# A change to a kernel

A Trainium2 kernel in Tile for eight cores. Each change is traced through the code before it is run; then its result is given, and at the end why.

## The inputs

From the reference program:

~~~python
kernel_name = 'mk_seq_postln_d1_jaxref_r8_a663a2'
~~~

The reference program's inputs, by name, type and shape, before any split over the cores:

~~~text
L0_attn_x: bfloat16 [1, 2048, 256]
L0_attn_Wq: bfloat16 [256, 256]
L0_attn_Wkv_down: bfloat16 [256, 64]
L0_attn_Wk_up: bfloat16 [64, 256]
L0_attn_Wv_up: bfloat16 [64, 256]
L0_ffn_gate_w: bfloat16 [16, 256]
L0_ffn_w1: bfloat16 [16, 176, 256]
L0_ffn_w2: bfloat16 [16, 256, 176]
L0_ffn_w3: bfloat16 [16, 176, 256]
L0_ffn_sw1: bfloat16 [352, 256]
L0_ffn_sw2: bfloat16 [256, 352]
L0_ffn_sw3: bfloat16 [352, 256]
~~~

## The kernel

This version passes the check below. Lines that stand in the diff are not repeated here, as marked.

~~~python
import numpy as np
import ml_dtypes
import concourse.bass as bass
import concourse.tile as tile
from concourse import mybir
BF = mybir.dt.bfloat16
F32 = mybir.dt.float32
FR = mybir.dt.float32r
U32 = mybir.dt.uint32
ACT = mybir.ActivationFunctionType
ALU = mybir.AluOpType
ALL = [list(range(8))]
AXES = ("core_a", "core_b", "hbm")
SHIFT = 80.0
def input_shard_spec():
    return {
        "L0_attn_Wq": (None, AXES),
        "L0_attn_Wk_up": (None, AXES),
        "L0_attn_Wv_up": (None, AXES),
        "L0_ffn_w1": (AXES, None, None),
        "L0_ffn_w2": (AXES, None, None),
        "L0_ffn_w3": (AXES, None, None),
        "L0_ffn_sw1": (AXES, None),
        "L0_ffn_sw2": (None, AXES),
        "L0_ffn_sw3": (AXES, None),
    }
def _rope_table():
    freqs = 1.0 / 10000.0 ** (np.arange(0, 12, 2, dtype=np.float32) / 12)
    emb = np.arange(2048, dtype=np.float32)[:, None] * freqs[None, :].astype(np.float32)
    c, s = np.cos(emb), np.sin(emb)
    t = np.zeros((2048, 32), np.float32)
    t[:, :4] = 1.0
    t[:, 4:16:2] = c
    t[:, 5:16:2] = c
    t[:, 18:24] = -s
# ... lines 36 to 73 stand in the diff
        nc.scalar.dma_start(out=wu[:, 0:32], in_=ins["L0_attn_Wk_up"][:, :])
        nc.scalar.dma_start(out=wu[:, 32:64], in_=ins["L0_attn_Wv_up"][:, :])
        wall = cp.tile([128, 2, 96], BF, name="wall")
# ... lines 77 to 109 stand in the diff
            nc.gpsimd.memset(t[:], 1.0)
            nc.gpsimd.affine_select(t[:], t[:], pattern=[[-1, 128]], compare_op=ALU.is_equal, fill=0.0, base=0, channel_multiplier=1)
        qk = cp.tile([128, 16, 4, 64], BF, name="qk")
        nc.gpsimd.memset(qk[:, :, :, 48:64], 0.0)
        nc.gpsimd.memset(qk[:, :, 0:2, 48:49], -SHIFT)
        nc.gpsimd.memset(qk[:, :, 2:4, 48:50], 1.0)
        va = cp.tile([128, 16, 98], FR, name="va")
        vz = cp.tile([128, 49], F32, name="vz")
        nc.gpsimd.memset(vz[:], 0.0)
        nc.gpsimd.memset(vz[:, 16:17], 1.0)
        for h in range(2):
            nc.gpsimd.tensor_copy(va[:, :, 49 * h + 16:49 * h + 49], vz[:, 16:49].unsqueeze(1).broadcast_to([128, 16, 33]))
        iota = cp.tile([128, 16], F32, name="iota")
        nc.gpsimd.iota(iota[:], pattern=[[1, 16]], base=0, channel_multiplier=0, allow_small_or_imprecise_dtypes=True)
        mhalf = cp.tile([128, 1], F32, name="mhalf")
# ... lines 125 to 163 stand in the diff
            tab = rope[:, js, :].unsqueeze(2)
# ... lines 165 to 248 stand in the diff
        w13 = cp.tile([128, 8, 2, 2, 396], BF, name="w13")
        w2T = cp.tile([128, 8, 3, 256], BF, name="w2T")
# ... lines 251 to 265 stand in the diff
                    nc.tensor.transpose(pw[:, c, 128 * h:128 * h + 128], w2n[:, h, 128 * c:128 * c + 128], idb[:])
# ... lines 267 to 272 stand in the diff
            nc.vector.tensor_copy(gT[:], pg[:])
            with tc.collective(replica_groups=ALL, shared_outs=[w13[:], w2T[:], w2L[:]], sems=1) as cc:
                (recv,) = cc.sems
                inc = cc.remote_dma_broadcast_einops(w13[:].rearrange("p r a h c -> p r (a h c)"), s13[:].rearrange("p a h c -> p (a h c)"), remote_sem=recv, repeat="R p f -> S p R f")
                inc += cc.remote_dma_broadcast_einops(w2T[:].rearrange("p r c d -> p r (c d)"), s2[:].rearrange("p c d -> p (c d)"), remote_sem=recv, repeat="R p f -> S p R f")
# ... lines 278 to 409 stand in the diff
~~~

## The check

Each version is built for the chip and then run in the instruction-level simulator with its race detector on. The run must end, and the outputs must be finite and agree with the reference within bounds. A version can fail by a data race, a semaphore race, a deadlock, NaN or inf, wrong values, a read of memory that it has not written, or a refusal by the build. The simulator fills memory that was never written with NaN and refuses most reads of bytes that still belong to an earlier tile. Tile gives a tile its slot at its first write; tiles of one tag take their slots in the order in which the code first writes them, while other ready work may be reordered; a deadlock over slots is found when the kernel is built.

## Change 1, to the kernel above

~~~diff
--- before.py
+++ after.py
@@ -36,38 +36,32 @@
     t[:, 26:32] = s
     return np.ascontiguousarray(t.reshape(16, 128, 32).transpose(1, 0, 2))
 def _selectors():
-    i = np.arange(384)
-    within = np.where(i < 176, 0, np.where(i < 352, 1, -1))
-    e = np.concatenate([np.where(within < 0, 16, 2 * r + within) for r in range(8)] + [np.full(96, 16)])
+    e = np.zeros((8, 3, 128), np.int64)
+    for r in range(8):
+        e[r, 0], e[r, 1] = 2 * r, 2 * r + 1
+        e[r, 2, 0:48], e[r, 2, 48:96], e[r, 2, 96:128] = 2 * r, 2 * r + 1, 16
+    e = e.reshape(-1)
     return (e[None, :] == np.arange(17)[:, None]).astype(ml_dtypes.bfloat16)
-def weave(main, side, every):
-    n = 0
-    alive = True
-    for _ in main:
-        n += 1
-        if alive and n % every == 0:
-            alive = next(side, "end") != "end"
-    for _ in side:
-        pass
 def kernel(tc, ins, outs):
     nc = tc.nc
     x = ins["L0_attn_x"]
-    out = outs[0]
-    pid = nc.sync.partition_id()
+    out = outs[0].rearrange("b s d -> (b s) d")
+    xf = x.rearrange("b s d -> (b s) d")
     rope_d = nc.inline_tensor(_rope_table(), name="ropetab")
     sel_d = nc.inline_tensor(_selectors(), name="seltab")
+    g_dram = nc.dram_tensor("g_dram", [2, 16, 128], BF)
     with (
         tc.sbuf_pool(name="const", bufs=1) as cp,
         tc.sbuf_pool(name="work", bufs=2) as wp,
-        tc.sbuf_pool(name="pbuf", bufs=6) as ppool,
+        tc.sbuf_pool(name="pbuf", bufs=8) as ppool,
         tc.psum_pool(name="ps_s", bufs=3) as ps_s,
         tc.psum_pool(name="ps_o", bufs=2) as ps_o,
         tc.psum_pool(name="ps_m", bufs=2) as ps_m,
         tc.psum_pool(name="ps_y", bufs=1) as ps_y,
+        tc.manual_schedule(engines={mybir.EngineType.PE, mybir.EngineType.Activation, mybir.EngineType.SP}),
     ):
-        x_sb = cp.tile([128, 16, 256], BF, name="x_sb")
-        xv = x.rearrange("b (t p) d -> p (b t) d", p=128)
-        nc.sync.dma_start(out=x_sb[:, 0:4, :], in_=xv[:, 0:4, :])
+        xT = cp.tile([128, 2, 2048], BF, name="xT")
+        nc.sync.dma_start_transpose(out=xT[:, :, 0:512], in_=xf[0:512, :])
         wd = cp.tile([128, 2, 64], BF, name="wd")
         nc.scalar.dma_start(out=wd[:], in_=ins["L0_attn_Wkv_down"].rearrange("(h p) l -> p h l", p=128))
         wu = cp.tile([64, 64], BF, name="wu")
@@ -77,33 +71,37 @@
         wlo = cp.tile([128, 2, 64], BF, name="wlo")
         nc.scalar.dma_start(out=wall[:, :, 0:32], in_=ins["L0_attn_Wq"].rearrange("(h p) c -> p h c", p=128))
         rope = cp.tile([128, 16, 32], F32, name="rope")
-        nc.sync.dma_start(out=rope[:], in_=rope_d[:, :, :])
-        for j in range(1, 4):
-            nc.sync.dma_start(out=x_sb[:, 4 * j:4 * j + 4, :], in_=xv[:, 4 * j:4 * j + 4, :])
+        nc.scalar.dma_start(out=rope[:, 0:4, :], in_=rope_d[:, 0:4, :])
+        nc.sync.dma_start_transpose(out=xT[:, :, 512:1024], in_=xf[512:1024, :])
+        nc.scalar.dma_start(out=rope[:, 4:16, :], in_=rope_d[:, 4:16, :])
+        for j in (2, 3):
+            nc.sync.dma_start_transpose(out=xT[:, :, 512 * j:512 * j + 512], in_=xf[512 * j:512 * j + 512, :])
         nat = {}
         for nm, snm in (("w1", "sw1"), ("w3", "sw3")):
             t = cp.tile([128, 3, 256], BF, name=nm + "n")
             tl = cp.tile([12, 256], BF, name=nm + "l")
-            flat = ins["L0_ffn_" + nm].rearrange("e i d -> (e i) d")
+            w = ins["L0_ffn_" + nm]
             sh = ins["L0_ffn_" + snm]
-            nc.sync.dma_start(out=t[:, 0:2, :], in_=flat[0:256, :].rearrange("(c p) d -> p c d", p=128))
-            nc.sync.dma_start(out=t[0:96, 2, :], in_=flat[256:352, :])
+            nc.sync.dma_start(out=t[:, 0:2, :], in_=w[:, 0:128, :].rearrange("e p d -> p e d"))
+            nc.sync.dma_start(out=t[0:48, 2, :], in_=w[0, 128:176, :])
+            nc.sync.dma_start(out=t[48:96, 2, :], in_=w[1, 128:176, :])
             nc.sync.dma_start(out=t[96:128, 2, :], in_=sh[0:32, :])
             nc.sync.dma_start(out=tl[:], in_=sh[32:44, :])
             nat[nm] = (t, tl)
         w2n = cp.tile([128, 2, 396], BF, name="w2n")
         for h in range(2):
-            nc.sync.dma_start(
-                out=w2n[:, h, 0:352].rearrange("p (e i) -> p e i", e=2),
-                in_=ins["L0_ffn_w2"][:, 128 * h:128 * h + 128, :].rearrange("e p i -> p e i"),
-            )
+            src = ins["L0_ffn_w2"][:, 128 * h:128 * h + 128, :].rearrange("e p i -> p e i")
+            nc.sync.dma_start(out=w2n[:, h, 0:256].rearrange("p (e i) -> p e i", e=2), in_=src[:, :, 0:128])
+            nc.sync.dma_start(out=w2n[:, h, 256:352].rearrange("p (e i) -> p e i", e=2), in_=src[:, :, 128:176])
         nc.sync.dma_start(out=w2n[:, :, 352:396], in_=ins["L0_ffn_sw2"].rearrange("(h p) i -> p h i", p=128))
         gw = cp.tile([16, 256], BF, name="gw")
         nc.sync.dma_start(out=gw[:], in_=ins["L0_ffn_gate_w"][:, :])
-        sel = cp.tile([128, 3168], BF, name="sel")
-        xo = cp.tile([128, 2, 256], BF, name="xo")
-        xov = x.rearrange("b (h r p) d -> (b r) p h d", h=2, r=8)
-        nc.sync.dma_start(out=xo[:], in_=xov[bass.ds(pid, 1)].rearrange("o p h d -> (o p) h d"))
+        pid = nc.sync.partition_id()
+        xo = [cp.tile([n, 256], BF, name=f"xo{i}") for i, n in enumerate((128, 64, 64))]
+        for t, (t0, n) in zip(xo, ((0, 128), (1024, 64), (1536, 64))):
+            v = xf[t0:t0 + 8 * n, :].rearrange("(r p) d -> r p d", r=8)
+            nc.sync.dma_start(out=t[:], in_=v[bass.ds(pid, 1)].rearrange("o p d -> (o p) d"))
+        sel = cp.tile([128, 3072], BF, name="sel")
         idb = cp.tile([128, 128], BF, name="idb")
         idf = cp.tile([128, 128], F32, name="idf")
         for t in (idb, idf):
@@ -125,39 +123,32 @@
         nc.gpsimd.memset(mhalf[:], -0.5)
         nc.gpsimd.memset(sel[:], 0.0)
         nc.sync.dma_start(out=sel[0:17, :], in_=sel_d[:, :])
-        gts = []
-        for hf in range(2):
-            gt = cp.tile([128, 128], BF, name=f"gt{hf}")
-            nc.gpsimd.memset(gt[:], 0.0)
-            gts.append(gt)
-        pd = ps_m.tile([64, 256], BF, name="pd", tag="m")
-        for h in range(2):
-            nc.tensor.transpose(pd[:, 128 * h:128 * h + 128], wd[:, h, :], idb[:])
-        wdT = cp.tile([64, 256], BF, name="wdT")
-        nc.vector.tensor_copy(wdT[:], pd[:])
-        pf = ps_m.tile([128, 2, 64], F32, name="pf", tag="m")
-        for h in range(2):
-            nc.tensor.matmul(pf[:, h, :], wdT[:, 128 * h:128 * h + 128], wu[:], start=True, stop=True)
-        nc.vector.tensor_copy(wall[:, :, 32:96], pf[:])
-        nc.vector.tensor_tensor(wlo[:], pf[:], wall[:, :, 32:96], ALU.subtract)
+        gt = cp.tile([128, 64], BF, name="gt")
+        nc.gpsimd.memset(gt[:], 0.0)
+        gb = [cp.tile([128, 8, 3, n], BF, name=f"gb{i}") for i, n in enumerate((128, 64, 64))]
+        for i in range(2):
+            nc.gpsimd.memset(gb[i][96:128, :, 2, :], 0.5)
+        def fold_weights():
+            pd = ps_m.tile([64, 256], BF, name="pd", tag="m")
+            for h in range(2):
+                nc.tensor.transpose(pd[:, 128 * h:128 * h + 128], wd[:, h, :], idb[:])
+            wdT = cp.tile([64, 256], BF, name="wdT")
+            nc.vector.tensor_copy(wdT[:], pd[:])
+            pf = ps_m.tile([128, 2, 64], F32, name="pf", tag="m")
+            for h in range(2):
+                nc.tensor.matmul(pf[:, h, :], wdT[:, 128 * h:128 * h + 128], wu[:], start=True, stop=True)
+            nc.vector.tensor_copy(wall[:, :, 32:96], pf[:])
+            nc.vector.tensor_tensor(wlo[:], pf[:], wall[:, :, 32:96], ALU.subtract)
         qT = cp.tile([128, 2048], BF, name="qT")
         kT = cp.tile([128, 2048], BF, name="kT")
-        def prep(j):
+        def qkv(j):
             js = slice(4 * j, 4 * j + 4)
-            xT = wp.tile([128, 2, 512], BF, name="xT")
-            pt = ps_m.tile([128, 2, 512], BF, name="pt", tag="m")
-            for i in range(4):
-                for h in range(2):
-                    nc.tensor.transpose(pt[:, h, 128 * i:128 * i + 128], x_sb[:, 4 * j + i, 128 * h:128 * h + 128], idb[:])
-            nc.vector.tensor_copy(xT[:], pt[:])
-            yield
             pq = ps_m.tile([128, 4, 96], F32, name="pq", tag="m")
             for i in range(4):
                 for h in range(2):
-                    xt = xT[:, h, 128 * i:128 * i + 128]
+                    xt = xT[:, h, 512 * j + 128 * i:512 * j + 128 * i + 128]
                     nc.tensor.matmul(pq[:, i, :], xt, wall[:, h, :], start=h == 0, stop=False)
                     nc.tensor.matmul(pq[:, i, 32:96], xt, wlo[:, h, :], start=False, stop=h == 1)
-            nc.scalar.copy(va[:, js, :].rearrange("p t (h c) -> p t h c", h=2)[:, :, :, 0:16], pq[:, :, 64:96].rearrange("p t (h c) -> p t h c", h=2))
             src = pq[:, :, 0:64].rearrange("p t (h c) -> p t h c", h=4)
             a = wp.tile([128, 4, 4, 16], F32, name="ra")
             b = wp.tile([128, 4, 4, 16], F32, name="rb")
@@ -165,84 +156,87 @@
             nc.vector.tensor_tensor(a[:], src, tab[:, :, :, 0:16].broadcast_to([128, 4, 4, 16]), ALU.mult)
             nc.vector.tensor_tensor(b[:, :, :, 0::2], src[:, :, :, 1::2], tab[:, :, :, 16:24].broadcast_to([128, 4, 4, 8]), ALU.mult)
             nc.vector.tensor_tensor(b[:, :, :, 1::2], src[:, :, :, 0::2], tab[:, :, :, 24:32].broadcast_to([128, 4, 4, 8]), ALU.mult)
+            nc.scalar.copy(va[:, js, :].rearrange("p t (h c) -> p t h c", h=2)[:, :, :, 0:16], pq[:, :, 64:96].rearrange("p t (h c) -> p t h c", h=2))
             nc.vector.tensor_tensor(a[:], a[:], b[:], ALU.add)
             nc.vector.tensor_copy(qk[:, js, :, 0:16], a[:])
             nc.vector.tensor_tensor(qk[:, js, 0:2, 16:32], a[:, :, 0:2, :], qk[:, js, 0:2, 0:16], ALU.subtract)
             nc.vector.tensor_tensor(qk[:, js, 2:4, 32:48], a[:, :, 2:4, :], qk[:, js, 2:4, 0:16], ALU.subtract)
             nc.vector.tensor_copy(qk[:, js, 0:2, 32:48], qk[:, js, 0:2, 0:16])
             nc.vector.tensor_copy(qk[:, js, 2:4, 16:32], qk[:, js, 2:4, 0:16])
-            yield
+        def qk_turn(j):
             pr = ps_m.tile([128, 2, 512], BF, name="pr", tag="m")
-            for s in range(2):
+            for s in (1, 0):
                 for i in range(4):
                     nc.tensor.transpose(pr[:, s, 128 * i:128 * i + 128], qk[:, 4 * j + i, 2 * s:2 * s + 2].rearrange("p h c -> p (h c)"), idb[:])
+            nc.vector.tensor_copy(kT[:, 512 * j:512 * j + 512], pr[:, 1, :])
             nc.vector.tensor_copy(qT[:, 512 * j:512 * j + 512], pr[:, 0, :])
-            nc.vector.tensor_copy(kT[:, 512 * j:512 * j + 512], pr[:, 1, :])
-            yield
-        o_send = [cp.tile([128, 8, 34], F32, name=f"o_send{h}") for h in range(2)]
-        o_recv = [cp.tile([128, 8, 34], F32, name=f"o_recv{h}") for h in range(2)]
-        def attend(j):
-            po = [ps_o.tile([49, 512], F32, name="po", tag="o") for _ in range(2)]
-            groups = [[(kb, 0, 512, 0)] for kb in range(4 * j + 1)]
-            groups.append([(4 * j + 1, 0, 384, 128), (4 * j + 3, 384, 128, 384)])
-            groups.append([(4 * j + 2, 0, 256, 256)])
-            count = [0, 0]
-            total = 2 * (4 * j + 4)
-            def scores(g):
+        o_send = [cp.tile([n, 8, 34], F32, name=f"o_send{i}") for i, n in enumerate((128, 64, 64))]
+        o_recv = [cp.tile([n, 8, 34], F32, name=f"o_recv{i}") for i, n in enumerate((128, 64, 64))]
+        class Block:
+            def __init__(self, j):
+                self.j = j
+                self.groups = [[(4 * j + 1, 0, 384, 128), (4 * j + 3, 384, 128, 384)], [(4 * j + 2, 0, 256, 256)]]
+                self.groups += [[(kb, 0, 512, 0)] for kb in range(4 * j, -1, -1)]
+                self.count = [0, 0]
+                self.total = 2 * (4 * j + 4)
+                self.po = None
+            def scores(self, g):
+                j = self.j
                 width = sum(s[2] for s in g)
-                ps = []
-                for h in range(2):
-                    s_ps = ps_s.tile([128, 512], F32, name="s_ps", tag="s")
-                    for kb, off, w, qo in g:
+                s_ps = [ps_s.tile([128, 512], F32, name="s_ps", tag="s") for _ in range(2)]
+                for kb, off, w, qo in g:
+                    for h in range(2):
                         nc.tensor.matmul(
-                            s_ps[:, off:off + w],
+                            s_ps[h][:, off:off + w],
                             kT[64 * h:64 * h + 50, 128 * kb:128 * kb + 128],
                             qT[64 * h:64 * h + 50, 512 * j + qo:512 * j + 512],
                             start=True, stop=True, tile_position=(64 * h, 0),
                         )
+                ps = []
+                for h in range(2):
                     p_sb = ppool.tile([128, 512], FR, name="p_sb", tag="p")
-                    nc.scalar.activation(p_sb[:, 0:width], s_ps[:, 0:width], ACT.Exp, scale=0.25)
+                    nc.scalar.activation(p_sb[:, 0:width], s_ps[h][:, 0:width], ACT.Exp, scale=0.25)
                     for kb, off, w, qo in g:
                         if kb >= 4 * j:
                             seg = p_sb[:, off:off + 128]
                             nc.gpsimd.affine_select(seg, seg, pattern=[[1, 128]], compare_op=ALU.is_ge, fill=0.0, base=0, channel_multiplier=-1)
                     ps.append(p_sb)
                 return ps
-            def values(g, ps):
+            def values(self, g, ps):
+                if self.po is None:
+                    self.po = [ps_o.tile([49, 512], F32, name="po", tag="o") for _ in range(2)]
                 for kb, off, w, qo in g:
                     for h in range(2):
                         for z in range(2):
                             nc.tensor.matmul(
-                                po[z][:, qo:512],
+                                self.po[z][:, qo:512],
                                 va[64 * z:64 * z + 64, kb, 17 * h:17 * h + 49],
                                 ps[h][64 * z:64 * z + 64, off:off + w],
-                                start=count[z] == 0, stop=count[z] == total - 1,
+                                start=self.count[z] == 0, stop=self.count[z] == self.total - 1,
                                 tile_position=(64 * z, 0), skip_group_check=True,
                             )
-                            count[z] += 1
-            prev = None
-            for g in groups:
-                ps = scores(g)
-                if prev is not None:
-                    values(*prev)
-                prev = (g, ps)
-                yield
-            values(*prev)
-            o_sb = wp.tile([49, 512], F32, name="o_sb")
-            nc.scalar.copy(o_sb[:], po[0][:])
-            nc.vector.tensor_tensor(o_sb[:], o_sb[:], po[1][:], ALU.add)
-            ot = ps_m.tile([128, 4, 64], F32, name="ot", tag="m")
-            for i in range(4):
-                nc.tensor.transpose(ot[:, i, 0:49], o_sb[:, 128 * i:128 * i + 128], idf[0:49, 0:49])
-            dst = o_send[j // 2][:, 4 * (j % 2):4 * (j % 2) + 4, :].rearrange("p s (h c) -> p s h c", h=2)
-            nc.vector.tensor_copy(dst[:, :, 0, :], ot[:, :, 0:17])
-            nc.vector.tensor_copy(dst[:, :, 1, :], ot[:, :, 32:49])
-            yield
-        def exchange(hf):
-            with tc.collective(replica_groups=ALL, shared_outs=[o_recv[hf][:]], sems=1) as cc:
+                            self.count[z] += 1
+            def evacuate(self):
+                self.oa = wp.tile([49, 512], F32, name="oa")
+                ob = wp.tile([49, 512], F32, name="ob")
+                nc.scalar.copy(self.oa[:], self.po[0][:])
+                nc.vector.tensor_copy(ob[:], self.po[1][:])
+                nc.vector.tensor_tensor(self.oa[:], self.oa[:], ob[:], ALU.add)
+            def turn(self):
+                j = self.j
+                n = 128 if j < 2 else 64
+                m = 512 // n
+                ot = ps_m.tile([n, m, 64], F32, name="ot", tag="m")
+                for i in range(m):
+                    nc.tensor.transpose(ot[:, i, 0:49], self.oa[:, n * i:n * i + n], idf[0:49, 0:49])
+                dst = o_send[max(j - 1, 0)][:, (4 * j if j < 2 else 0):(4 * j + 4 if j < 2 else 8), :].rearrange("p s (h c) -> p s h c", h=2)
+                src = ot[:].rearrange("p s (h c) -> p s h c", h=2)[:, :, :, 0:17]
+                nc.vector.tensor_copy(dst, src)
+        def exchange(i):
+            with tc.collective(replica_groups=ALL, shared_outs=[o_recv[i][:]], sems=1) as cc:
                 (recv,) = cc.sems
-                inc = cc.remote_dma_broadcast_einops(o_recv[hf][:], o_send[hf][:], remote_sem=recv, rearrange="R p S f -> S p R f")
-                cc.wait_inc(recv, inc, acquire=[o_recv[hf][:]])
+                inc = cc.remote_dma_broadcast_einops(o_recv[i][:], o_send[i][:], remote_sem=recv, rearrange="R p S f -> S p R f")
+                cc.wait_inc(recv, inc, acquire=[o_recv[i][:]])
         s13 = cp.tile([128, 2, 2, 396], BF, name="s13")
         s2 = cp.tile([128, 3, 256], BF, name="s2")
         s2l = cp.tile([12, 256], BF, name="s2l")
@@ -251,15 +245,15 @@
         w2L = cp.tile([96, 256], BF, name="w2L")
         gT = cp.tile([128, 2, 16], BF, name="gT")
         w13L = cp.tile([128, 2, 2, 8, 12], BF, name="w13L")
-        def prep_weights():
-            for k, nm in enumerate(("w1", "w3")):
-                t, tl = nat[nm]
-                pw = ps_m.tile([128, 2, 512], BF, name="pw", tag="m")
-                for h in range(2):
-                    for c in range(3):
-                        nc.tensor.transpose(pw[:, h, 128 * c:128 * c + 128], t[:, c, 128 * h:128 * h + 128], idb[:])
-                    nc.tensor.transpose(pw[:, h, 384:396], tl[:, 128 * h:128 * h + 128], idb[0:12, 0:12])
-                nc.vector.tensor_copy(s13[:, k], pw[:, :, 0:396])
+        def turn_w13(k):
+            t, tl = nat[("w1", "w3")[k]]
+            pw = ps_m.tile([128, 2, 512], BF, name="pw", tag="m")
+            for h in range(2):
+                for c in range(3):
+                    nc.tensor.transpose(pw[:, h, 128 * c:128 * c + 128], t[:, c, 128 * h:128 * h + 128], idb[:])
+                nc.tensor.transpose(pw[:, h, 384:396], tl[:, 128 * h:128 * h + 128], idb[0:12, 0:12])
+            nc.vector.tensor_copy(s13[:, k], pw[:, :, 0:396])
+        def turn_w2():
             pw = ps_m.tile([128, 4, 256], BF, name="pw2", tag="m")
             for h in range(2):
                 for c in range(3):
@@ -267,6 +261,7 @@
                 nc.tensor.transpose(pw[0:12, 3, 128 * h:128 * h + 128], w2n[:, h, 384:396], idb[:])
             nc.vector.tensor_copy(s2[:], pw[:, 0:3, :])
             nc.vector.tensor_copy(s2l[:], pw[0:12, 3, :])
+        def gather_weights():
             pg = ps_m.tile([128, 2, 16], BF, name="pg", tag="m")
             for h in range(2):
                 nc.tensor.transpose(pg[:, h, :], gw[:, 128 * h:128 * h + 128], idb[0:16, 0:16])
@@ -278,132 +273,260 @@
                 inc += cc.remote_dma_broadcast_einops(w2L[:], s2l[:], remote_sem=recv, repeat="R p f -> S (R p) f")
                 cc.wait_inc(recv, inc, acquire=[w13[:], w2T[:], w2L[:]])
             nc.gpsimd.tensor_copy(w13L[:], w13[:, :, :, :, 384:396].rearrange("p r k h c -> p k h r c"))
-        fin_s = [cp.tile([128, 256], BF, name=f"fin_s{h}") for h in range(2)]
-        fin_r = [cp.tile([128, 8, 256], BF, name=f"fin_r{h}") for h in range(2)]
-        def layernorm(dst, src):
+        def layernorm(dst, src, n):
             st = wp.tile([128, 6], F32, name="st")
-            nc.vector.bn_stats(st[:], src)
+            nc.vector.bn_stats(st[0:n], src)
             mv = wp.tile([128, 2], F32, name="mv")
-            nc.vector.bn_aggr(mv[:], st[:])
+            nc.vector.bn_aggr(mv[0:n], st[0:n])
             ve = wp.tile([128, 1], F32, name="ve")
-            nc.vector.tensor_scalar(ve[:], mv[:, 1:2], 1e-5, None, ALU.add)
+            nc.vector.tensor_scalar(ve[0:n], mv[0:n, 1:2], 1e-5, None, ALU.add)
             rs = wp.tile([128, 1], F32, name="rs")
-            nc.gpsimd.tensor_tensor(rs[:], ve[:], mhalf[:], ALU.pow)
-            nc.vector.tensor_scalar(dst, src, mv[:, 0:1], rs[:], ALU.subtract, ALU.mult)
-        def w13c(k, r, c, h):
-            return w13[:, r, k, h, 128 * c:128 * c + 128] if r < 8 else w13L[:, k, h].rearrange("p r c -> p (r c)")
-        chunks = [(r, c) for r in range(8) for c in range(3)] + [(8, 0)]
-        def moe(hf, silu):
-            half = 1.0 if silu else 0.5
-            o = o_recv[hf][:].rearrange("p r (h c) -> p r h c", h=2)
-            rl = wp.tile([128, 8, 2, 1], F32, name="rl")
-            nc.vector.reciprocal(rl[:], o[:, :, :, 16:17])
-            xr = wp.tile([128, 256], F32, name="xr")
-            nc.vector.tensor_tensor(xr[:].rearrange("p (r h c) -> p r h c", r=8, h=2), o[:, :, :, 0:16], rl[:].broadcast_to([128, 8, 2, 16]), ALU.mult)
-            nc.vector.tensor_tensor(xr[:], xr[:], xo[:, hf, :], ALU.add)
-            x1 = wp.tile([128, 256], F32, name="x1")
-            layernorm(x1[:], xr[:])
-            yield
-            px = ps_m.tile([128, 2, 128], F32, name="px", tag="m")
-            for h in range(2):
-                nc.tensor.transpose(px[:, h, :], x1[:, 128 * h:128 * h + 128], idf[:])
-            xh = wp.tile([128, 2, 128], BF, name="xh")
-            xl = wp.tile([128, 2, 128], BF, name="xl")
-            nc.vector.tensor_copy(xh[:], px[:])
-            nc.vector.tensor_tensor(xl[:], px[:], xh[:], ALU.subtract)
-            pl = ps_m.tile([128, 16], F32, name="pl", tag="m")
-            n = 0
-            for t in (xh, xl):
+            nc.gpsimd.tensor_tensor(rs[0:n], ve[0:n], mhalf[0:n], ALU.pow)
+            nc.vector.tensor_scalar(dst, src, mv[0:n, 0:1], rs[0:n], ALU.subtract, ALU.mult)
+        def w13c(k, c, h):
+            return w13[:, c // 3, k, h, 128 * (c % 3):128 * (c % 3) + 128] if c < 24 else w13L[:, k, h].rearrange("p r c -> p (r c)")
+        class Piece:
+            def __init__(self, i, tail):
+                self.i, self.n, self.tail = i, (128, 64, 64)[i], tail
+                n = self.n
+                self.base = (0, 1024, 1536)[i]
+                self.x1 = cp.tile([n, 256], F32, name=f"x1_{i}")
+                self.xh = cp.tile([128, 2, n], BF, name=f"xh_{i}")
+                self.hT = cp.tile([128, 25, n], BF, name=f"hT_{i}")
+                self.fs = cp.tile([n, 256], BF, name=f"fs_{i}")
+                self.fr = cp.tile([n, 8, 256], BF, name=f"fr_{i}")
+                per = 256 // n
+                self.batches = [list(range(c, c + per)) for c in range(0, 24, per)] + [[24]]
+                self.y = None
+            def norm(self):
+                n, i = self.n, self.i
+                o = o_recv[i][:].rearrange("p r (h c) -> p r h c", h=2)
+                rl = wp.tile([n, 8, 2, 1], F32, name=f"rl{i}")
+                nc.vector.reciprocal(rl[:], o[:, :, :, 16:17])
+                xr = wp.tile([n, 256], F32, name=f"xr{i}")
+                nc.vector.tensor_tensor(xr[:].rearrange("p (r h c) -> p r h c", r=8, h=2), o[:, :, :, 0:16], rl[:].broadcast_to([n, 8, 2, 16]), ALU.mult)
+                nc.vector.tensor_tensor(xr[:], xr[:], xo[i][:], ALU.add)
+                layernorm(self.x1[:], xr[:], n)
+            def turn(self):
+                n = self.n
+                px = ps_m.tile([128, 2, 128], F32, name="px", tag="m")
                 for h in range(2):
-                    nc.tensor.matmul(pl[:], t[:, h, :], gT[:, h, :], start=n == 0, stop=n == 3)
-                    n += 1
-            lg = wp.tile([128, 16], F32, name="lg")
-            nc.vector.tensor_copy(lg[:], pl[:])
-            m8 = wp.tile([128, 8], F32, name="m8")
-            i8 = wp.tile([128, 8], U32, name="i8")
-            nc.vector.max(m8[:], lg[:])
-            nc.vector.max_index(i8[:], m8[:], lg[:])
-            nm = wp.tile([128, 1], F32, name="nm")
-            nc.vector.tensor_scalar(nm[:], m8[:, 0:1], -1.0, None, ALU.mult)
-            eg = wp.tile([128, 16], F32, name="eg")
-            se = wp.tile([128, 1], F32, name="se")
-            nc.scalar.activation(eg[:], lg[:], ACT.Exp, bias=nm[:], accum_out=se[:])
-            fi = wp.tile([128, 2], F32, name="fi")
-            nc.vector.tensor_copy(fi[:], i8[:, 0:2])
-            mk = wp.tile([128, 16], F32, name="mk")
-            nc.vector.tensor_scalar(mk[:], iota[:], fi[:, 0:1], None, ALU.is_equal)
-            nc.vector.scalar_tensor_tensor(mk[:], iota[:], fi[:, 1:2], mk[:], ALU.is_equal, ALU.add)
-            re = wp.tile([128, 1], F32, name="re")
-            nc.vector.reciprocal(re[:], se[:])
-            nc.vector.tensor_scalar(mk[:], mk[:], re[:], half, ALU.mult, ALU.mult)
-            g = wp.tile([128, 17], BF, name="g")
-            nc.vector.memset(g[:, 16:17], half)
-            nc.vector.tensor_tensor(g[:, 0:16], eg[:], mk[:], ALU.mult)
-            pgt = ps_m.tile([17, 128], BF, name="pgt", tag="m")
-            nc.tensor.transpose(pgt[:], g[:], idb[:])
-            gt = gts[hf]
-            nc.vector.tensor_copy(gt[0:17, :], pgt[:])
-            yield
-            y = ps_y.tile([128, 256], F32, name="y", tag="y")
-            hT = wp.tile([128, 25, 128], BF, name="hT")
-            step = 4 if silu else 2
-            for c0 in range(0, 25, step):
-                cs = list(range(c0, min(c0 + step, 25)))
+                    nc.tensor.transpose(px[:, h, 0:n], self.x1[:, 128 * h:128 * h + 128], idf[0:n, 0:n])
+                self.xl = wp.tile([128, 2, n], BF, name=f"xl{self.i}")
+                nc.vector.tensor_copy(self.xh[:], px[:, :, 0:n])
+                nc.vector.tensor_tensor(self.xl[:], px[:, :, 0:n], self.xh[:], ALU.subtract)
+            def gate(self):
+                n, i = self.n, self.i
+                pl = ps_m.tile([n, 16], F32, name="pl", tag="m")
+                k = 0
+                for t in (self.xh, self.xl):
+                    for h in range(2):
+                        nc.tensor.matmul(pl[:], t[:, h, :], gT[:, h, :], start=k == 0, stop=k == 3)
+                        k += 1
+                lg = wp.tile([n, 16], F32, name=f"lg{i}")
+                nc.vector.tensor_copy(lg[:], pl[:])
+                m8 = wp.tile([n, 8], F32, name=f"m8{i}")
+                i8 = wp.tile([n, 8], U32, name=f"i8{i}")
+                nc.vector.max(m8[:], lg[:])
+                nm = wp.tile([n, 1], F32, name=f"nm{i}")
+                nc.vector.tensor_scalar(nm[:], m8[:, 0:1], -1.0, None, ALU.mult)
+                nc.vector.max_index(i8[:], m8[:], lg[:])
+                self.eg = wp.tile([n, 16], F32, name=f"eg{i}")
+                self.se = wp.tile([n, 1], F32, name=f"se{i}")
+                fi = wp.tile([n, 2], F32, name=f"fi{i}")
+                nc.vector.tensor_copy(fi[:], i8[:, 0:2])
+                self.mk = wp.tile([n, 16], F32, name=f"mk{i}")
+                nc.vector.tensor_scalar(self.mk[:], iota[0:n], fi[:, 0:1], None, ALU.is_equal)
+                nc.vector.scalar_tensor_tensor(self.mk[:], iota[0:n], fi[:, 1:2], self.mk[:], ALU.is_equal, ALU.add)
+                self.lg, self.nm = lg, nm
+            def gate_exp(self):
+                n, i = self.n, self.i
+                nc.scalar.activation(self.eg[:], self.lg[:], ACT.Exp, bias=self.nm[:], accum_out=self.se[:])
+                re = wp.tile([n, 1], F32, name=f"re{i}")
+                nc.vector.reciprocal(re[:], self.se[:])
+                nc.vector.tensor_scalar(self.mk[:], self.mk[:], re[:], 0.5, ALU.mult, ALU.mult)
+                self.g = wp.tile([n, 17], BF, name=f"g{i}")
+                nc.vector.memset(self.g[:, 16:17], 0.5)
+                nc.vector.tensor_tensor(self.g[:, 0:16], self.eg[:], self.mk[:], ALU.mult)
+            def gate_turn(self):
+                n, i = self.n, self.i
+                pgt = ps_m.tile([17, n], BF, name="pgt", tag="m")
+                nc.tensor.transpose(pgt[:], self.g[:], idb[0:n, 0:n])
+                nc.vector.tensor_copy(gt[0:17, :], pgt[:]) if self.tail else self.spread(pgt)
+            def spread(self, pgt):
+                n, i = self.n, self.i
+                gs = wp.tile([16, n], BF, name=f"gs{i}")
+                nc.vector.tensor_copy(gs[:], pgt[0:16, :])
+                gd = g_dram[i][:, 0:n]
+                nc.sync.dma_start(out=gd, in_=gs[:])
+                gv = gd.rearrange("(r w) t -> r w t", w=2)
+                for w in range(2):
+                    nc.sync.dma_start(out=gb[i][:, :, w, :], in_=gv[:, w, :].unsqueeze(0).broadcast_to([128, 8, n]))
+                for w in range(2):
+                    nc.sync.dma_start(out=gb[i][48 * w:48 * w + 48, :, 2, :], in_=gv[:, w, :].unsqueeze(0).broadcast_to([48, 8, n]))
+            def spread_pe(self, b):
+                n, i = self.n, self.i
+                pg = ps_m.tile([128, 8, n], F32, name="pgb", tag="m")
+                for c in range(8):
+                    nc.tensor.matmul(pg[:, c, :], sel[:, 128 * (8 * b + c):128 * (8 * b + c) + 128], gt[:], start=True, stop=True)
+                nc.scalar.copy(gb[i][:].rearrange("p r w t -> p (r w) t")[:, 8 * b:8 * b + 8, :], pg[:])
+            def up(self, b):
+                n, i = self.n, self.i
+                cs = self.batches[b]
+                m = 96 if cs[0] == 24 else 128
                 nn = len(cs)
-                if silu:
-                    h1 = ps_s.tile([128, 4, 128], F32, name="h1", tag="s")
-                    h3 = ps_o.tile([128, 4, 128], F32, name="h3", tag="o")
-                    h1, h3 = h1[:, 0:nn], h3[:, 0:nn]
+                per = 256 // n
+                if self.tail and b % 5 >= 2:
+                    u = ps_s.tile([128, 2, per, n], F32, name="u", tag="s")
                 else:
-                    u = ps_m.tile([128, 2, 2, 128], F32, name="u", tag="m")
-                    h1, h3 = u[:, 0, 0:nn], u[:, 1, 0:nn]
-                for k, dst in ((0, h1), (1, h3)):
+                    u = ps_m.tile([128, 2, per, n], F32, name="u", tag="m")
+                for k in range(2):
                     for c in cs:
-                        m = 96 if c == 24 else 128
                         for h in range(2):
-                            nc.tensor.matmul(dst[0:m, c - c0, :], w13c(k, *chunks[c], h), xh[:, h, :], start=h == 0, stop=h == 1)
-                pgb = ps_m.tile([128, 4, 128], F32, name="pgb", tag="m")
-                for c in cs:
-                    m = 96 if c == 24 else 128
-                    nc.tensor.matmul(pgb[0:m, c - c0, :], sel[:, 128 * c:128 * c + m], gt[:], start=True, stop=True)
-                m = 96 if c0 == 24 else 128
-                uu = wp.tile([128, 4, 128], BF, name="uu", tag="uu")
-                if silu:
-                    nc.scalar.activation(uu[0:m, 0:nn], h1[0:m], ACT.Silu)
+                            nc.tensor.matmul(u[0:m, k, c - cs[0], :], w13c(k, c, h), self.xh[:, h, :], start=h == 0, stop=h == 1)
+                h1, h3 = u[0:m, 0, 0:nn], u[0:m, 1, 0:nn]
+                hT = self.hT[0:m, cs[0]:cs[0] + nn, :]
+                th = wp.tile([128, per, n], BF, name=f"th{i}", bufs=8 if self.tail else 3)[0:m, 0:nn]
+                uu = wp.tile([128, per, n], BF, name=f"uu{i}", bufs=8 if self.tail else 3)[0:m, 0:nn]
+                nc.scalar.activation(th, h1, ACT.Tanh, scale=0.5)
+                nc.vector.scalar_tensor_tensor(uu, th, 1.0, h1, ALU.add, ALU.mult)
+                if m == 96:
+                    nc.vector.scalar_tensor_tensor(hT, uu, 0.5, h3, ALU.mult, ALU.mult)
                 else:
-                    th = wp.tile([128, 2, 128], BF, name="th", tag="th")
-                    nc.scalar.activation(th[0:m, 0:nn], h1[0:m], ACT.Tanh, scale=0.5)
-                    nc.vector.scalar_tensor_tensor(uu[0:m, 0:nn], th[0:m, 0:nn], 1.0, h1[0:m], ALU.add, ALU.mult)
-                nc.vector.tensor_tensor(uu[0:m, 0:nn], uu[0:m, 0:nn], h3[0:m], ALU.mult)
-                nc.vector.tensor_tensor(hT[0:m, c0:c0 + nn, :], uu[0:m, 0:nn], pgb[0:m, 0:nn], ALU.mult)
-                for c in cs:
-                    r, cc = chunks[c]
-                    if r < 8:
-                        nc.tensor.matmul(y[:], hT[:, c, :], w2T[:, r, cc, :], start=c == 0, stop=False)
+                    nc.vector.tensor_tensor(uu, uu, h3, ALU.mult)
+                    self.uu = uu
+                    if not self.tail:
+                        self.weigh(b, uu)
+            def weigh(self, b, uu):
+                cs = self.batches[b]
+                if cs[0] < 24:
+                    sl = slice(cs[0], cs[0] + len(cs))
+                    g = gb[self.i][:].rearrange("p r w t -> p (r w) t")[:, sl, :]
+                    nc.vector.tensor_tensor(self.hT[:, sl, :], uu, g, ALU.mult)
+            def down(self, b):
+                n, i = self.n, self.i
+                if self.y is None:
+                    shape = [128, 256] if n == 128 else [128, 2, n]
+                    self.y = ps_o.tile(shape, F32, name="y", tag="o") if self.tail else ps_y.tile(shape, F32, name="y", tag="y")
+                for c in self.batches[b]:
+                    hT = self.hT[:, c, :] if c < 24 else self.hT[0:96, c, :]
+                    w2 = w2T[:, c // 3, c % 3, :] if c < 24 else w2L[:]
+                    if n == 128:
+                        nc.tensor.matmul(self.y[:], hT, w2, start=c == 0, stop=c == 24)
                     else:
-                        nc.tensor.matmul(y[:], hT[0:96, c, :], w2L[:], start=False, stop=True)
-                yield
-            x2 = wp.tile([128, 256], F32, name="x2")
-            nc.vector.tensor_tensor(x2[:], x1[:], y[:], ALU.add)
-            layernorm(fin_s[hf][:], x2[:])
-            yield
-        def finish(hf):
-            with tc.collective(replica_groups=ALL, shared_outs=[fin_r[hf][:]], sems=1) as cc:
-                (recv,) = cc.sems
-                inc = cc.remote_dma_broadcast_einops(fin_r[hf][:], fin_s[hf][:], remote_sem=recv, repeat="R p f -> S p R f")
-                cc.wait_inc(recv, inc, acquire=[fin_r[hf][:]])
-            nc.sync.dma_start(out=out.rearrange("b (h r p) d -> h p (b r) d", h=2, r=8)[hf], in_=fin_r[hf][:])
-        def run(g):
-            for _ in g:
-                pass
-        run(prep(0))
-        weave(attend(0), prep(1), 1)
-        prep_weights()
-        weave(attend(1), prep(2), 2)
-        exchange(0)
-        weave(attend(2), prep(3), 2)
-        weave(attend(3), moe(0, False), 1)
-        exchange(1)
-        finish(0)
-        run(moe(1, True))
-        finish(1)
+                        for h in range(2):
+                            nc.tensor.matmul(self.y[:, h, :], w2[:, 128 * h:128 * h + 128], hT, start=c == 0 and h == 0, stop=c == 24 and h == 1, skip_group_check=True)
+            def close(self):
+                n, i = self.n, self.i
+                y = self.y
+                if n == 64:
+                    ys = wp.tile([128, 2, n], F32, name=f"ys{i}")
+                    nc.scalar.copy(ys[:], y[:])
+                    y = ps_m.tile([n, 256], F32, name="yt", tag="m")
+                    for h in range(2):
+                        nc.tensor.transpose(y[:, 128 * h:128 * h + 128], ys[:, h, :], idf[:])
+                x2 = wp.tile([n, 256], F32, name=f"x2{i}")
+                nc.vector.tensor_tensor(x2[:], self.x1[:], y[:], ALU.add)
+                layernorm(self.fs[:], x2[:], n)
+            def publish(self):
+                n, i = self.n, self.i
+                with tc.collective(replica_groups=ALL, shared_outs=[self.fr[:]], sems=1) as cc:
+                    (recv,) = cc.sems
+                    inc = cc.remote_dma_broadcast_einops(self.fr[:], self.fs[:], remote_sem=recv, repeat="R p f -> S p R f")
+                    cc.wait_inc(recv, inc, acquire=[self.fr[:]])
+                nc.sync.dma_start(out=out[self.base:self.base + 8 * n, :].rearrange("(r p) d -> p r d", r=8), in_=self.fr[:])
+        P = [Piece(0, False), Piece(1, False), Piece(2, True)]
+        blocks = [Block(j) for j in range(4)]
+        steps = [(bl, g) for bl in blocks for g in bl.groups]
+        last = {}
+        for n, (bl, g) in enumerate(steps):
+            last[bl.j] = n
+        side = []
+        def add(step, fn, *a):
+            side.append((step, fn, a))
+        def add_piece(p, step):
+            add(step, p.turn)
+            add(step + 1, p.gate)
+            add(step + 3, p.gate_exp)
+            add(step + 4, p.gate_turn)
+            nb = len(p.batches)
+            for b in range(nb + 1):
+                if b < nb:
+                    add(step + 4, p.up, b)
+                if b:
+                    add(step + 4, p.down, b - 1)
+            add(step + 4, p.close)
+            add(step + 4, p.publish)
+        add(0, turn_w13, 0)
+        add(0, qk_turn, 1)
+        add(1, turn_w13, 1)
+        add(2, qkv, 2)
+        add(3, turn_w2)
+        add(4, gather_weights)
+        add(5, qk_turn, 2)
+        add(8, qkv, 3)
+        add(last[1] + 2, lambda: (blocks[1].turn(), exchange(0), P[0].norm()))
+        add(last[1] + 3, qk_turn, 3)
+        add_piece(P[0], last[1] + 8)
+        side1 = list(side)
+        side.clear()
+        add(last[2] + 2, lambda: (blocks[2].turn(), exchange(1), P[1].norm()))
+        add_piece(P[1], last[2] + 9)
+        side2 = list(side)
+        queues = [side1, side2]
+        def pop(step, k):
+            for _ in range(k):
+                for q in queues:
+                    if q and q[0][0] <= step:
+                        _, fn, a = q.pop(0)
+                        fn(*a)
+                        break
+        fold_weights()
+        qkv(0)
+        qkv(1)
+        qk_turn(0)
+        LOOK = 2
+        ready = {}
+        for n in range(LOOK):
+            ready[n] = steps[n][0].scores(steps[n][1])
+        for n, (bl, g) in enumerate(steps):
+            if n + LOOK < len(steps):
+                pop(n, 1)
+                ready[n + LOOK] = steps[n + LOOK][0].scores(steps[n + LOOK][1])
+            pop(n, 1 if n > last[1] else 0)
+            bl.values(g, ready.pop(n))
+            if n == last[bl.j]:
+                bl.evacuate()
+                if bl.j == 0:
+                    side1.insert(0, (n + 2, bl.turn, ()))
+        pop(10 ** 6, 2)
+        blocks[3].turn()
+        exchange(2)
+        P[2].norm()
+        while any(queues):
+            pop(10 ** 6, 1)
+        p = P[2]
+        p.turn()
+        p.gate()
+        us = []
+        def up(b):
+            p.up(b)
+            us.append(p.uu)
+        up(0)
+        p.gate_exp()
+        up(1)
+        up(2)
+        p.gate_turn()
+        up(3)
+        for b in range(3):
+            p.spread_pe(b)
+        for b in range(4):
+            p.weigh(b, us[b])
+        for b in range(4, 7):
+            up(b)
+            p.weigh(b, us[b])
+            p.down(b - 4)
+        for b in range(3, 7):
+            p.down(b)
+        p.close()
+        p.publish()
~~~

### Trace

1. The hunks in diff order.
 - `_selectors` goes to 8×3×128 = 3072 columns, and `weave` goes. `g_dram` [2,16,128] is new, pbuf goes 6→8, and PE, Activation and SP become `manual_schedule`.
 - `x_sb` is replaced by `xT` [128,2,2048] through `dma_start_transpose`; rope is loaded in two parts.
 - w1, w3 and w2 loads take a new order. `xo` becomes three tiles of 128, 64 and 64 rows.
 - `gt` [128,64] and three `gb` tiles are new. Prep becomes `qkv` and `qk_turn`.
 - Attention becomes `Block`: diagonal groups first, two score tiles of tag "s" per step, `oa`/`ob`, o_send/o_recv in three pieces.
 - The MoE becomes `Piece`, with `spread`, `spread_pe`, `weigh`, `down` and `publish`, driven by `pop`.

2. Weight order against selectors. Chunk 2 of w1 holds rows 0:48 of expert 0's tail, 48:96 of expert 1's, and 96:128 shared. `e[r, 2, 0:48], e[r, 2, 48:96], e[r, 2, 96:128] = 2 * r, 2 * r + 1, 16` says the same. w2n has columns 0:256 as two heads of 128, 256:352 as two tails of 48, then 44 shared; chunk 2 is 48+48+32, and the last 12 go to `pw[0:12, 3, …]`. The three orders agree.

3. Who writes `gb` before `weigh`? For i = 0 and 1, `spread` fills w=0 and w=1 on 128 partitions and slot 2 on 0:48 and 48:96; `gb[i][96:128, :, 2, :]` is memset to 0.5. For i = 2, `spread_pe` for b = 0, 1, 2 copies 8 chunks each, 24 in all. `sel` is zeroed and rows 0:17 loaded; `gt` is zeroed and rows 0:17 copied. Every byte has a writer.

4. Is the DRAM round trip ordered? `nc.sync.dma_start(out=gd, in_=gs[:])` and the reads of `gv` sit on one SP queue, and the Trainium skill states that the same queue does not order a DMA that reads another's write; only a completion wait does. Both are traced accesses to the one tensor `g_dram`, with overlapping ranges, outside any critical section, so a RAW edge with its semaphore is what dependency tracking yields. Pieces 0 and 1 use separate `g_dram[i]`. No printed line bypasses that tracking; this remains the riskiest access.

5. Accumulation with the new group order. The first matmul of `values` writes `po[z][:, 128:512]` with start; columns 0:128 are first written several groups later with start false. Would they add stale data? The Trainium skill says the start clears the bits of the whole 2 KiB bank on the quadrants written, and a later matmul overwrites where a bit is clear. So h=0 of kb=4j overwrites columns 0:128 and h=1 adds. The two z halves are different row tiles but write separate `po` tiles, hence separate banks. The same property covers `y` [128,2,64]: only c=0, h=0 starts, and h=1 finds clear bits.

6. Run the schedule. Groups per block are 3, 7, 11, 15, so last = 2, 9, 20, 35.
 - n=0 pops turn_w13(0); n=1 pops qk_turn(1), just before the scores of step 3, block 1's first. n=2 pops turn_w13(1), and block 0's turn is inserted at step 4.
 - n=4 pops that turn, n=5 qkv(2), n=6 turn_w2, n=7 gather_weights, n=8 qk_turn(2), just before the scores of step 10, block 2's first.
 - n=9 pops qkv(3), n=11 turns block 1 and runs exchange(0) and norm, n=12 qk_turn(3); block 3's scores come at n=19.
 - P0: turn at 17, gate 18, gate_exp 20, gate_turn and up(0) at 21. 27 items remain; n=22..33 take 24, n=34 and 35 one each, and the final pop takes publish and then block 2's turn.
 Each consumer is issued after its producer.

7. Slots. Scores use two "s" slots of three per step; the next step's second tile waits for an exp that precedes it on ACT. Three score steps before `values(0)` hold 6 `p_sb` of 8. `oa` has two slots: at n=35 blocks 2 and 3 are live, block 1's was read at n=11. In the tail, u of b = 2, 3, 4 uses "s", the others "m"; each is released by the `uu` multiply, or by the hT write for b=6, neither of which waits on `weigh`. Seven `th` and `uu` tiles fit 8 slots. `y` takes "o" after block 3's evacuation. P1's `y` waits for P0's close, issued earlier. Is there a cycle? None appears.

8. PSUM sizes: u is 2×2×128×4 or 2×4×64×4 = 2048 bytes; `pgb` 8×64×4 = 2048; `ot` with n=64 is 8×64×4 = 2048. Pools total 3+2+2+1 = 8 banks.

9. SBUF bytes per partition. Const: about 143,200 (w13 25,344; gb, w2T and fr 12,288 each; hT 12,800; qk and xT 8,192 each; the rest smaller). Work, two slots unless stated: ra/rb/oa/ob 12,288; xr and x2 12,288; xl 2,048; ys 2,048; th and uu 14,336; gs 768; small ones about 3,400; together about 47,100. pbuf 8×2048 = 16,384. The sum is about 207,000 against about 212,800, some 6 KB spare.

10. Token mapping. Blocks 0 and 1 send 128-token slices to core 4j+i; block 2 sends 64-token slices from 1024 and block 3 from 1536. `xo` uses (0,128), (1024,64), (1536,64), and `self.base` with `(r p)` uses the same. `ot` columns 0:17 and 32:49 match the old copies. The mapping holds.

11. Tail batches: n=64 gives 6 batches of 4 plus [24]. `down` runs 0, 1, 2 in the loop, then 3..6. `up(6)` leaves the old `self.uu`, but `weigh(6)` does nothing since cs[0] is 24, and hT there is `0.5*uu*h3`. With `th+1` times h1, 0.5 completes silu, and the gates carry 0.5 too.

12. Operands. `scalar_tensor_tensor` reads at most one PSUM input each; `x1 + y` one; Pool touches only SBUF. The DMA transpose is 2-byte, to SBUF, issued from SP; its [128,2,512] output with column h·128+p is what `xT[:, h, …]` reads. Transposes beside remote sends are serialized by the scheduler. Does any input start in another quadrant? All two-input VectorE operands start at partition 0.

13. Weighing: no step leads to a failure. The riskiest new access is the `g_dram` write and re-read, closed by tracked overlap on one tensor; next is the transposed load's three-dimensional output. A pass is forecast.

Verdict before the run: it passes the check (chance of passing: 70 in 100).

### Result

The version passed the check.

## Why change 1 passed

A near version read memory that it had not written, or went out of bounds:

~~~text
concourse.bass_interp.WorkerFailure: Worker process crashed during simulation: 1 (exit code 1), 2 (exit code 1), 3 (exit code 1), 4 (exit code 1), 5 (exit code 1), 6 (exit code 1), 8 (exit code 1)
Worker 1 raised RuntimeError: Attempt to read data for sbuf tensor gb2_190 (id: 32) accessed memory that's uninitialized
(The other workers' errors are in this exception's `raised`, and on stderr.)
~~~

From that version to this one:

~~~diff
--- before.py
+++ after.py
@@ -387,6 +387,6 @@
                 h1, h3 = u[0:m, 0, 0:nn], u[0:m, 1, 0:nn]
                 hT = self.hT[0:m, cs[0]:cs[0] + nn, :]
-                th = wp.tile([128, per, n], BF, name=f"th{i}", bufs=3)[0:m, 0:nn]
-                uu = wp.tile([128, per, n], BF, name=f"uu{i}", bufs=3)[0:m, 0:nn]
+                th = wp.tile([128, per, n], BF, name=f"th{i}", bufs=8 if self.tail else 3)[0:m, 0:nn]
+                uu = wp.tile([128, per, n], BF, name=f"uu{i}", bufs=8 if self.tail else 3)[0:m, 0:nn]
                 nc.scalar.activation(th, h1, ACT.Tanh, scale=0.5)
                 nc.vector.scalar_tensor_tensor(uu, th, 1.0, h1, ALU.add, ALU.mult)
@@ -395,6 +395,13 @@
                 else:
                     nc.vector.tensor_tensor(uu, uu, h3, ALU.mult)
-                    g = gb[i][:].rearrange("p r w t -> p (r w) t")[:, cs[0]:cs[0] + nn, :]
-                    nc.vector.tensor_tensor(hT, uu, g, ALU.mult)
+                    self.uu = uu
+                    if not self.tail:
+                        self.weigh(b, uu)
+            def weigh(self, b, uu):
+                cs = self.batches[b]
+                if cs[0] < 24:
+                    sl = slice(cs[0], cs[0] + len(cs))
+                    g = gb[self.i][:].rearrange("p r w t -> p (r w) t")[:, sl, :]
+                    nc.vector.tensor_tensor(self.hT[:, sl, :], uu, g, ALU.mult)
             def down(self, b):
                 n, i = self.n, self.i
@@ -502,14 +509,21 @@
         p.turn()
         p.gate()
-        p.up(0)
+        us = []
+        def up(b):
+            p.up(b)
+            us.append(p.uu)
+        up(0)
         p.gate_exp()
-        p.up(1)
-        p.up(2)
+        up(1)
+        up(2)
         p.gate_turn()
-        p.up(3)
+        up(3)
         for b in range(3):
             p.spread_pe(b)
+        for b in range(4):
+            p.weigh(b, us[b])
         for b in range(4, 7):
-            p.up(b)
+            up(b)
+            p.weigh(b, us[b])
             p.down(b - 4)
         for b in range(3, 7):
~~~

The easiest place to break is the third piece's gate tile. The change presets, to 0.5, only part of two tiles, `for i in range(2):` with `gb[i][96:128, :, 2, :]`, so nothing fills `gb[2]` until `spread_pe`. The tail nevertheless runs `up(0)` to `up(3)` before any `spread_pe`, to overlap them with the gate.

It holds because `up` no longer touches `gb` for the tail. It keeps `self.uu = uu` and weighs at once only under `if not self.tail`. The driver then runs `for b in range(3): p.spread_pe(b)`, 8 chunks each and 24 in all, before `for b in range(4): p.weigh(b, us[b])`. Each `weigh` precedes the `down` that reads its `hT`.

The near version multiplied by `gb[i]` inside `up`, so `p.up(0)` read `gb2` with its writers later in the code. Dependencies follow code order, so a later write cannot feed an earlier read. The message names `gb2_190` as uninitialized, which fits. That such a read fails comes from the check's statement and that message.

Deferral keeps four `uu` tiles live, and `bufs=8 if self.tail else 3` makes room. With 3 slots the fourth would have to wait for one freed by a `weigh` that stands later in the code; VectorE is not under `manual_schedule`, so that `weigh` may be moved ahead, and whether such a build passes was not run.

On a chip. No chip run of this version is shown, and a pass in the simulator leaves that open.

The trace in hindsight. Step 3 came nearest: it listed writers for all 24 chunks of `gb[2]`, but it never set `spread_pe` against the first `weigh` in driver order, which is what the near version got wrong. Step 11 covered `up`, `weigh(6)` and `down`, again without that order. Step 7 counted the seven `uu` tiles against 8 slots correctly. Step 13 ranked `g_dram` as the main risk; the near version broke at `gb2`.

A false phrase stands in step 5: columns 0:128 are written "several groups later"; it is two, since `groups[2]` is `kb = 4 * j`. The overwrite argument stands. Step 1's "driven by `pop`" holds only for pieces 0 and 1; the code after the loops calls the third piece's methods itself.

The pass settles, for the simulator, the `g_dram` ordering and transposed load that step 13 ranked as the riskiest. Step 4 rested on how dependency tracking treats DRAM, and step 12 on the scheduler serializing transposes.

To carry over. When a producer is moved later than work started early for overlap, check in code order that every read of its tile follows the writes, and that the intermediates now held live have enough slots.
